# A change to a kernel

A Trainium2 kernel in raw Bass. Each change is traced through the code before it is run; then its result is given, and at the end why.

## The inputs

The reference program's inputs, by name, type and shape:

~~~text
x: float32 [6250, 256]
src: int32 [200000]
dst: int32 [200000]
L0_gnn_w1: float32 [256, 256]
L0_gnn_b1: float32 [256]
L0_gnn_g1: float32 [256]
L0_gnn_bt1: float32 [256]
L0_gnn_wg: float32 [512, 512]
L0_gnn_bg: float32 [512]
L0_gnn_gg: float32 [512]
L0_gnn_btg: float32 [512]
L0_gnn_w2: float32 [256, 512]
L0_gnn_b2: float32 [256]
L0_gnn_g2: float32 [256]
L0_gnn_bt2: float32 [256]
L0_ffn_Wr: float32 [256, 8]
L0_ffn_br: float32 [8]
L0_ffn_W1: float32 [8, 256, 256]
L0_ffn_b1: float32 [8, 256]
L0_ffn_g1: float32 [8, 256]
L0_ffn_be1: float32 [8, 256]
L0_ffn_m1: float32 [8, 256]
L0_ffn_v1: float32 [8, 256]
L0_ffn_W2: float32 [8, 256, 256]
L0_ffn_b2: float32 [8, 256]
L0_ffn_g2: float32 [8, 256]
L0_ffn_be2: float32 [8, 256]
L0_ffn_m2: float32 [8, 256]
L0_ffn_v2: float32 [8, 256]
L0_ffn_Wo: float32 [8, 256, 256]
L0_ffn_bo: float32 [8, 256]
~~~

## The kernel

This version passes the check below. Parts that the changes do not touch are left out, as marked.

~~~python
from contextlib import ExitStack
import numpy as np
import concourse.bass as bass
from concourse import mybir
F32 = mybir.dt.float32
F32R = mybir.dt.float32r
BF16 = mybir.dt.bfloat16
I32 = mybir.dt.int32
ALU = mybir.AluOpType
ACT = mybir.ActivationFunctionType
AXX = mybir.AxisListType.X
P = 128
N = 6250
C = 256
KC = C // P
E = 200000
NE = 8
NT = -(-N // P)
TPC = 7
NCH = NT // TPC
CW = TPC * P
NP = NT * P
TAIL = N - (NT - 1) * P
CUT = 512
PIECES = ((0, CUT), (CUT, CW - CUT))
LASTP = ((0, CUT), (CUT, CW - CUT - (NP - N)))
HW = CW // 2
NG = 7
# ... lines 29 to 34 stand in the diff
PSLOT = STEPS - NPE
PG = ROUNDS - 2
# ... lines 37 to 42 stand in the diff
HCOL = NG * NG
EPS = 1e-5
BN_EPS = 0.001
# ... lines 46 to 49 left out
EW = 3 * KC * C
PW = EW // 2
STEPN = NE * (NT // TPC)
assert NCH * TPC == NT and WIN * P >= E and (P - 1) * WIN < E and HR * HCOL >= WIN and HR == 4 * NE == PG and PG * NPE == P and SLOTS * NG == NT
class Plan:
# ... lines 55 to 58 left out
    def region(self, *names_sizes):
        at, out = self.base, {}
        for name, size in names_sizes:
            out[name] = at
            at += -(-size // 64) * 64
            assert at <= self.top, (name, at, self.top)
        return out, at
    def at(self, name, shape, dtype, offset):
        return self.nc.alloc_sbuf_tensor_at(name, shape, dtype, offset=offset)
def build(nc, io):
    ctx = ExitStack()
    with ctx:
        plan = Plan(nc)
        spare = []
        def sem(name):
            return spare.pop() if spare else ctx.enter_context(nc.semaphore(name))
        def wait(eng, s, value):
            eng.wait_ge(s, value)
        res_d = nc.dram_tensor("res_d", (NP, C), F32, kind="Internal").ap()
        runs = nc.dram_tensor("runs", (N + P * WIN, C), F32, kind="Internal").ap()
        wsp = nc.dram_tensor("wsp", (NE, P, 2 * EW), F32, kind="Internal").ap()
        srcT_d = nc.dram_tensor("srcT_d", (PG, NPE * P), F32, kind="Internal").ap()
        MAT = KC * NP * 4
        small = [("ident", P * 4), ("vecs", 2048), ("stats", 4 * 2 * NCH * 6 * 4), ("fine", 2048),
                 ("pos", NT * 4)]
# ... lines 84 to 151 left out
        def layer_stats(dve, arr, c, s_done):
# ... lines 153 to 158 left out
            dve.sem_inc(s_done, 1)
# ... lines 160 to 163 left out
        places = sub(free0, ("zT", MAT), ("gT", 2 * MAT), ("ring", 0), ("src", WIN * 4), ("pen", WIN * 4), ("oh", SLOTS * NPE * P * 4),
# ... lines 165 to 168 left out
        ring = plan.at("ring", [P, STEPS, C], F32, places["zT"])
        src_i = plan.at("src_i", [P, WIN], I32, places["src"])
        pen = plan.at("pen", [P, WIN], F32, places["pen"])
# ... lines 172 to 199 left out
        ones = plan.at("ones", [P, P], F32, p2["ones"])
# ... lines 201 to 206 left out
        nodeneg = plan.at("nodeneg", [P, NT], F32, p2["nodeneg"])
# ... lines 208 to 218 left out
        s_x = [sem(f"s_x{c}") for c in range(NCH)]
        s_vec, s_w1, s_rg, s_rb, s_dst = sem("s_vec"), sem("s_w1"), sem("s_rg"), sem("s_rb"), sem("s_dst")
        s_zero, s_idn, s_w1s, s_wh, s_wl, s_bb, s_sgn = (sem("s_" + k) for k in "zero idn w1s wh wl bb sgn".split())
        s_mv, s_sd, s_rs, s_h0, s_T, s_hi, s_lo = (sem("s_" + k) for k in "mv sd rs h0 T hi lo".split())
        s_Z, s_z, s_xr, s_store = sem("s_Z"), sem("s_z"), sem("s_xr"), sem("s_store")
        s_bnd, s_src = sem("s_bnd"), sem("s_src")
        s_bnv, s_bsd = sem("s_bnv"), sem("s_bsd")
# ... lines 226 to 233 left out
        def bn_moments(dve, blocks, s_var):
# ... lines 235 to 237 left out
            dve.sem_inc(s_var, 1)
# ... lines 239 to 250 left out
        def bn_sqrt(act, blocks, s_var, s_sqrt, nth):
            act.wait_ge(s_var, nth)
            act.activation(bsd[:, 0:blocks], bmv[:, 0:blocks, 1], ACT.Sqrt, bias=dv("eps")).then_inc(s_sqrt, 1)
        def rows(dram, c, last):
            return dram[bass.ds(c * CW, CW), :].rearrange("(t p) n -> p t n", p=P)
        with nc.Block() as block:
            @block.sync
            def _(sp):
                sp.dma_start(w1r[:], io["w1T"]).then_inc(s_w1, 16)
                sp.dma_start(rowg[:], io["rows"][0:1, :].rearrange("a n -> (a n)").partition_broadcast(P)).then_inc(s_rg, 16)
                sp.dma_start(x_all[:, 0:TPC, :], rows(io["x"], 0, False)).then_inc(s_x[0], 16)
                sp.dma_start(b1r[:], io["rows"][1:2, :].rearrange("a n -> (a n)").partition_broadcast(P)).then_inc(s_rb, 16)
                sp.dma_start(vecs[:, 0:nvec], io["vecs"]).then_inc(s_vec, 16)
                for c in range(1, NCH - 1):
                    sp.dma_start(x_all[:, c * TPC:(c + 1) * TPC, :], rows(io["x"], c, False)).then_inc(s_x[c], 16)
                a = (NCH - 1) * CW
                sp.wait_ge(s_zero, 1)
                sp.dma_start(x_all[:, NT - TPC:NT - 1, :],
                             io["x"][a:a + (TPC - 1) * P, :].rearrange("(t p) n -> p t n", p=P)).then_inc(s_x[NCH - 1], 16)
                sp.dma_start(x_all[0:TAIL, NT - 1, :], io["x"][N - TAIL:N, :]).then_inc(s_x[NCH - 1], 16)
# ... lines 271 to 284 left out
            def _(pool):
# ... lines 286 to 294 left out
                pool.memset(ones[:], 1.0).then_inc(s_idn, 1)
# ... lines 296 to 303 left out
                pool.tensor_tensor(x_all[:, 0:TPC, :], x_all[:, 0:TPC, :], h0c[:], ALU.add).then_inc(s_xr, 1)
                pool.wait_ge(s_src, 48)
            @block.scalar
            def _(act):
                def root(c):
                    act.wait_ge(s_mv, c + 1)
                    act.activation(sd1, mv1[:, :, 1], ACT.Sqrt, bias=dv("eps")).then_inc(s_sd, 1)
# ... lines 311 to 313 left out
                def hi(c):
                    act.wait_ge(s_T, c + 1)
                    act.activation(h0h[c % 2][:], psk(), ACT.Copy).then_inc(s_hi, 1)
                def z_out(c):
                    act.wait_ge(s_Z, c + 1)
                    act.activation(z_all(c).rearrange("p t n -> p (t n)"), banks(4, 4)[:, 0:TPC * C], ACT.Copy).then_inc(s_z, 1)
                act.wait_ge(s_w1s, 1)
                act.activation(w1h[:], w1r[:], ACT.Copy).then_inc(s_wh, 1)
# ... lines 322 to 339 left out
            def _(dve):
                dve.memset(x_all[96:P, NT - 1, :], 0.0).then_inc(s_zero, 1)
# ... lines 342 to 347 left out
                def norm(c):
# ... lines 349 to 354 left out
                    dve.sem_inc(s_rs, 1)
# ... lines 356 to 391 left out
                dve.sem_inc(s_w1s, 1)
# ... lines 393 to 415 left out
                dve.tensor_scalar(dv("sgn"), dv("sgn"), 2.0, -1.0, ALU.mult, ALU.add)
                dve.drain()
                dve.tensor_tensor(dv("tmp")[:, 0:2], dv("sgn"), vec("g1"), ALU.mult)
                for c in range(NCH - 2):
# ... lines 420 to 426 left out
                    elif c < 4:
                        digits(c - 1)
            @block.tensor
            def _(pe):
# ... lines 431 to 439 left out
                def mm(c):
# ... lines 441 to 443 left out
                    for t in range(TPC):
                        o, cols = banks(4, 4)[:, t * C:(t + 1) * C], slice(t * P, (t + 1) * P)
                        pe.matmul(o, one2[:], bb[:], start=True, stop=False)
                        r = three(pe, o, [((h0h[c % 2][:, k, cols], h0l[c % 2][:, k, cols]), (w1h[:, k, :], w1l[:, k, :])) for k in range(KC)],
# ... lines 448 to 454 left out
                    mm(c)
                    if c + 2 < NCH:
                        turn(c + 2)
# ... lines 458 to 467 stand in the diff
        war = plan.at("war", [P, KC, 512], F32, w["wa"])
        wbq = plan.at("wbq", [P, KC, 512], F32, w["wb"])
        wah = plan.at("wah", [P, KC, 512], F32R, w["wah"])
        wal = plan.at("wal", [P, KC, 512], F32R, w["wal"])
        zs = [plan.at(f"zs{j}", [P, 2, KC, CUT], F32R, at) for j, at in enumerate((w["zs0"], w["zs1"], w["wa"]))]
        w = sub(places["oh"], ("tailT", KC * P * 4), ("scan", KC * P * 4), ("fix", C * 4), ("rowx", 3 * P * 4))
        tailT = plan.at("tailT", [P, KC, P], F32, w["tailT"])
        scan = plan.at("scan", [P, KC, P], F32, w["scan"])
        fix = plan.at("fix", [P, C], F32, w["fix"])
# ... lines 477 to 492 stand in the diff
            for i in range(PG):
                body(i, i % 2, (i // 2, i % 2) if i < 2 * NE else None)
        def piece_of(n):
            a, w = PIECES[n % 2]
            return n // 2, a, w
        def turned(n):
# ... lines 499 to 504 stand in the diff
            @block.gpsimd
# ... lines 506 to 514 stand in the diff
                                                    ).then_inc(s_g[g], 16)
            @block.scalar
            def _(act):
                def picks_out(i):
                    two = (4, 2)[i % 2]
                    act.wait_ge(s_acc0, i + 1)
# ... lines 521 to 546 stand in the diff
                                   ids[:, bass.ds(h, 1), :].rearrange("p a n -> p (a n)"), ACT.Copy).then_inc(s_idp, 1)
                def body(i, h, piece):
                    hots(i, h, 0)
                    if i:
                        picks_out(i - 1)
                    if i < PG - 1:
                        if i:
                            wait(act, s_ohd, ND * i)
                        numbers(i + 1, 1 - h)
# ... lines 556 to 565 stand in the diff
                for c in range(NCH):
                    act.activation(z_hi(c), z_all(c), ACT.Copy).then_inc(s_zh, 1)
                bn_sqrt(act, KC, s_bnv, s_bsd, 1)
# ... lines 569 to 571 left out
                def columns(n, k):
                    act.wait_ge(s_tt, 4 * NCH + KC * n + k + 1)
                    _, _, w = piece_of(n)
                    for a in range(2):
                        r = act.activation(zs[n % 3][:, a, k, 0:w], ps[:, turned(n) + a, 0:w], ACT.Copy)
                    r.then_inc(s_tev, 1)
                def sums(n, m):
                    c, a, w = piece_of(n)
# ... lines 580 to 586 stand in the diff
                result(PG)
                act.wait_ge(s_wa, 32)
                act.wait_ge(s_wd, 1)
                for k in range(KC):
                    r = act.activation(wah[:, k, :], war[:, k, :], ACT.Copy, scale=dv("a1", k))
# ... lines 592 to 599 left out
            def _(sp):
                sp.wait_ge(s_srcS, 1)
                sp.dma_start(srcT_d.rearrange("g (s w) -> (g s) w", w=P), srcTs[:]).then_inc(s_srcD, 16)
                sp.wait_ge(s_srcD, 16)
# ... lines 604 to 621 stand in the diff
                        wait(sp, s_ids, 16 * i + 16)
                        if not first:
                            wait(sp, s_oha, NA * i)
# ... lines 625 to 648 stand in the diff
                    if k in GO:
# ... lines 650 to 663 stand in the diff
                    wait(dve, s_cnt, NG * i + g + 1)
                    at = HCOL * i + g * NG
                    dve.tensor_tensor(oh_lo[:], lo16[:, bass.ds(at, NG)].unsqueeze(2).to_broadcast([P, NG, P]),
                                      io_lo.unsqueeze(1).to_broadcast([P, NG, P]), ALU.is_equal)
                def high_hots(i, g):
                    at = HCOL * i + g * NG
                    dve.tensor_tensor(oh_hi[:], hi16[:, bass.ds(at, NG)].unsqueeze(2).to_broadcast([P, NG, NT]),
# ... lines 671 to 677 stand in the diff
                    dve.tensor_tensor(z_lo(c), z_all(c), z_hi(c).bitcast(F32), ALU.subtract).then_inc(s_zl, 1)
                def z_stats(c, last):
                    for m in range(KC):
# ... lines 681 to 683 left out
                def body(i, h, piece):
                    first = isinstance(i, int) and i == 0
                    wait(dve, s_idp, i + 1)
                    for g in range(NG):
                        k = GO[g]
# ... lines 689 to 691 left out
                        one_hot(i, h, g, BD[0])
                        chain(i, k + 1)
                        one_hot(i, h, g, BD[1])
                        chain(i, k + 2)
                        one_hot(i, h, g, BD[2])
# ... lines 697 to 700 left out
                        for k in range(GO[g] + 5, GO[g + 1]):
# ... lines 702 to 704 left out
                        if g == 3 and piece is not None:
                            low(i)
                dve.tensor_copy(srcf[:].rearrange("p (g s) -> p g s", s=NPE),
                                src_i[:, STEPS:STEPS * (PG + 1)].rearrange("p (g s) -> p g s", s=STEPS)[:, :, PSLOT:STEPS]).then_inc(s_srcf, 1)
# ... lines 709 to 712 left out
                dve.tensor_copy(io_hi, iota[:, 0:NT])
                dve.tensor_scalar(nodeneg[:], node_i[:], -1.0, None, ALU.mult)
                dve.drain()
                dve.sem_inc(s_bnd, 1)
# ... lines 717 to 725 left out
                dve.tensor_tensor(dv("bgx"), vec("bg"), ps[:, 1, 256:256 + GM], ALU.add).then_inc(s_bgx, 1)
                dve.tensor_tensor(war[:], war[:], wbq[:], ALU.subtract).then_inc(s_wd, 1)
                dve.wait_ge(s_c1, 1)
                dve.tensor_copy(count, ps[:, 0, 0:NT]).then_inc(s_c2, 1)
# ... lines 730 to 764 left out
                dve.tensor_scalar(has[:, 0:1], node[:, 0:1], float(WIN), float(N - 1), ALU.mult, ALU.add)
                dve.drain()
                dve.tensor_tensor(has[:, 0:1], has[:, 0:1], first_len, ALU.add)
# ... lines 768 to 770 left out
                dve.sem_inc(s_c4, 1)
                for k in range(GO[3], STEPS):
                    chain(PG, k)
                for k in range(STEPS):
                    chain(PG + 1, k)
            @block.tensor
            def _(pe):
                def counts(t):
                    wait(pe, s_oh, t + 1)
                    for n in range(NG):
                        r = pe.matmul(ps[:, 0, 0:NT], oh_lo[:, n, :], oh_hi[:, n, :], start=False, stop=False, skip_group_check=True)
                    r.then_inc(s_cnt, 1)
                def turn_back(i):
                    two = (4, 2)[i % 2]
                    pe.wait_ge(s_accS, i + 1)
                    for b in range(NPE):
                        for k in range(KC):
                            r = pe.transpose(ps[:, two + b // 2, b % 2 * C + k * P:b % 2 * C + (k + 1) * P],
                                             accT[:, k, b * P:(b + 1) * P], ident[:])
                    r.then_inc(s_back, 1)
                def picked(i):
                    two = (4, 2)[i % 2]
                    if i >= 2:
                        wait(pe, s_pe, i - 1)
                    for g in range(0, NG):
                        if i == 0:
                            wait(pe, s_zl, g + 1)
                        counts(NG * i + g)
# ... lines 799 to 813 stand in the diff
                        r = pe.matmul(ps[:, two + k, 0:2], zr[:], zr[:, 0:2], start=False, stop=True, skip_group_check=True)
                    r.then_inc(s_acc0, 1)
# ... lines 816 to 822 stand in the diff
                            u = 4 * c + 2 * m + j
                            if u >= 2:
                                pe.wait_ge(s_tst, u - 1)
# ... lines 826 to 831 left out
                counts(NG * HR)
                turn_back(PG - 1)
                pe.matmul(ps[:, 0, 0:NT], zr[:], zr[:, 0:NT], start=False, stop=True, skip_group_check=True).then_inc(s_c1, 1)
                def columns(n, k):
                    c, a, w = piece_of(n)
                    if n == 2 and k == 0:
                        pe.wait_ge(s_pe, PG)
# ... lines 839 to 845 left out
                def sums(n, m):
# ... lines 847 to 851 left out
                    cols = slice(m * P, (m + 1) * P)
                    three(pe, ps[:, 4 + m, 0:w],
                          [((wah[:, k, cols], wal[:, k, cols]), (zs[n % 3][:, 0, k, 0:w], zs[n % 3][:, 1, k, 0:w])) for k in range(KC)],
# ... lines 855 to 866 left out
                pe.matmul(ps[:, 0, 128:128 + NT], ones[:], cnt[:, 0, :], start=True, stop=True).then_inc(s_c3, 1)
# ... lines 868 to 877 left out
        s_fg, s_fx = sem("s_fg"), sem("s_fx")
        with nc.Block() as block:
            @block.vector
            def _(dve):
# ... lines 882 to 898 left out
                for k in range(KC):
                    r = dve.tensor_tensor(tailT[:, k, 1:P], scan[:, k, 0:P - 1], take_pen[:, 0:P - 1], ALU.add)
# ... lines 901 to 905 left out
            def _(pe):
                for k in range(KC):
                    r = pe.transpose(ps[:, 4, k * P:(k + 1) * P], ring[:, STEPS - 1, k * P:(k + 1) * P], ident[:])
# ... lines 909 to 914 left out
            def _(pool):
                pool.indirect_dma_start(fix[:], None, runs, bass.IndirectOffsetOnAxis(ap=fixi[:], axis=0)).then_inc(s_fg, 16)
                pool.wait_ge(s_p2d, 1)
                pool.indirect_dma_start(runs, bass.IndirectOffsetOnAxis(ap=fixi[:], axis=0), fix[:], None).then_inc(s_fx, 16)
                pool.wait_ge(s_fx, 16)
        q = sub(places["ring"], ("w2h", 4 * C * 4), ("w2l", 4 * C * 4), ("wbh", KC * 512 * 4), ("wbl", KC * 512 * 4),
# ... lines 921 to 923 left out
        gm = plan.at("gm", [P, NT, C], F32, places["zT"])
# ... lines 925 to 930 left out
        s_wb, s_wbh, s_wbl, s_w2, s_w2h, s_w2l = sem("s_wb"), sem("s_wbh"), sem("s_wbl"), sem("s_w2"), sem("s_w2h"), sem("s_w2l")
        s_gm = [sem(f"s_gm{t}") for t in range(TPC)]
        s_T3, s_mh, s_ml, s_G, s_gev = (sem("s3_" + k) for k in "T mh ml G gev".split())
        with nc.Block() as block:
            @block.sync
            def _(sp):
                sp.dma_start(wbr[:], io["wgT"][:, KC:2 * KC, :]).then_inc(s_wb, 16)
                sp.dma_start(w2r[:], io["w2T"]).then_inc(s_w2, 16)
                sp.wait_ge(s_wb, 16)
                sp.wait_ge(s_w2, 16)
# ... lines 941 to 946 stand in the diff
                        pool.indirect_dma_start(gm[:, c * TPC + t, :], None, runs,
                                                bass.IndirectOffsetOnAxis(ap=pos_i[:, c * TPC + t:c * TPC + t + 1], axis=0)).then_inc(s_gm[t], 16)
            @block.scalar
            def _(act):
                act.wait_ge(s_wb, 16)
                act.activation(wbh[:], wbr[:], ACT.Copy).then_inc(s_wbh, 1)
                act.wait_ge(s_w2, 16)
                act.activation(w2h[:], w2r[:], ACT.Copy).then_inc(s_w2h, 1)
                for c in range(NCH):
                    for b, (a, w) in enumerate(PIECES):
                        act.wait_ge(s_T3, 2 * c + b + 1)
                        for k in range(KC):
                            r = act.activation(mh[:, c % 2, k, a:a + w], psk()[:, k, a:a + w], ACT.Copy, scale=dv("a1", k))
# ... lines 960 to 963 left out
            def _(dve):
                dve.sem_inc(s_gev, 2)
# ... lines 966 to 976 left out
                def g_out(c, m):
                    dve.wait_ge(s_G, 2 * (GM * c + m) + 2)
                    gs = gT[:, c, m, :]
                    dve.tensor_tensor(gs, banks(4 + 2 * (m % 2), 2)[:, 0:CW], gs, ALU.add).then_inc(s_gev, 1)
# ... lines 981 to 1014 left out
                dve.sem_inc(s_bnv, 1)
                bn_affine(dve, GM, vec("gg"), vec("btg"), dv("ag"), dv("cg"), s_bsd, 2)
            @block.tensor
            def _(pe):
                def turn(c):
                    for t0, t1 in ((0, 4), (4, TPC)):
# ... lines 1021 to 1024 left out
                        r.then_inc(s_T3, 1)
                def sums(c, m):
                    pe.wait_ge(s_gev, GM * c + m + 1)
                    cols = slice(m * P, (m + 1) * P)
# ... lines 1029 to 1051 left out
        s_u, s_up, s_uh, s_ul, s_O, s_oev, s_uk, s_ulk = (sem("s4_" + k) for k in "u up uh ul O oev uk ulk".split())
        NH = 2 * NCH
        with nc.Block() as block:
# ... lines 1055 to 1059 left out
            def _(act):
                def gelu(n, k):
                    c, j = n // 2, n % 2
                    return act.activation(u[:, j, k, :], gT[:, c, k, j * HW:(j + 1) * HW], ACT.Gelu_apprx_tanh,
                                          bias=dv("cg", k), scale=dv("ag", k))
                for k in range(GM):
                    gelu(0, k).then_inc(s_uk, 1)
                for n in range(1, NH):
# ... lines 1068 to 1073 left out
                    act.activation(uh[:, n % 2, 0:2, :], u[:, n % 2, 0:2, :], ACT.Copy).then_inc(s_uh, 1)
# ... lines 1075 to 1082 left out
            def _(dve):
                dve.sem_inc(s_ul, 2)
                dve.sem_inc(s_oev, 2)
# ... lines 1086 to 1106 left out
                dve.sem_inc(s_ul, 1)
# ... lines 1108 to 1114 left out
            def _(pe):
                pe.sem_inc(s_O, 2)
                for k in range(GM):
                    pe.wait_ge(s_ulk, k + 1)
                    for m in range(KC):
                        cols = slice(m * P, (m + 1) * P)
# ... lines 1121 to 1123 left out
                for n in range(1, NH):
# ... lines 1125 to 1127 left out
                    for m in range(KC):
                        cols = slice(m * P, (m + 1) * P)
# ... lines 1130 to 1137 left out
        fw = plan.at("fw", [P, 3, 2, 3, KC, C], F32R, q["fw"])
# ... lines 1139 to 1146 left out
        h2h = plan.at("h2h", [P, KC, CW], F32R, q["h2h"])
        h2l = plan.at("h2l", [P, KC, CW], F32R, q["h2l"])
# ... lines 1149 to 1159 left out
        s_wr, s_z, s_v, s_V, s_x1, s_mv2, s_sd2, s_hn, s_N, s_nh, s_nl, s_L, s_lg, s_LT, s_lc, s_sub, s_exp, s_w = (
            sem("s5_" + k) for k in "wr z v V x1 mv2 sd2 hn N nh nl L lg LT lc sub exp w".split())
        s_sh, s_sl, s_wT, s_wTs, s_B, s_y0, s_wrh, s_wrl, s_bos, s_bol, s_bo, s_fsd, s_fs = (
            sem("s5_" + k) for k in "sh sl wT wTs B y0 wrh wrl bos bol bo fsd fs".split())
        s_mm, s_ev, s_hl6, s_acc, s_l3, s_outx = (sem("s6_" + k) for k in "mm ev hl acc l3 outx".split())
        s_res = [sem(f"s5_res{k}") for k in range(3)]
        s_rx = [ctx.enter_context(nc.semaphore(f"s5_rx{k}")) for k in range(3)]
        s_fw = [sem(f"s6_fw{k}") for k in range(3)]
        s_out = [sem(f"s6_out{k}") for k in range(3)]
# ... lines 1169 to 1176 left out
        with nc.Block() as block:
            @block.sync
            def _(sp):
                def residual(c):
                    sp.dma_start(y[:, c % 3, :, :], rows(res_d, c, False)).then_inc(s_res[c % 3], 16)
                def weights(n):
                    sp.dma_start(fw[:, n % 3, :, :, :, :].rearrange("p a j k n -> p (a j k n)").bitcast(F32), wsp[n % NE]).then_inc(s_fw[n % 3], 16)
                residual(0)
                sp.dma_start(wr[:], io["Wr"]).then_inc(s_wr, 16)
                sp.dma_start(br[:], io["br"]).then_inc(s_wr, 16)
# ... lines 1187 to 1191 left out
                for j in range(3):
                    sp.dma_start(bo[j * SLOT:j * SLOT + NE, :], io["bo"]).then_inc(s_bo, 16)
                for n in range(STEPN):
                    c, e = divmod(n, NE)
                    if c < LAST and e == NE - 1:
                        sp.wait_ge(s_acc, TPC * (n + 1))
                        sp.dma_start(rows(io["out"], c, False), y[:, c % 3, :, :]).then_inc(s_out[c % 3], 16)
# ... lines 1199 to 1206 left out
                sp.dma_start(io["out"][a:a + 4 * P, :].rearrange("(t p) n -> p t n", p=P), y[:, LAST % 3, 0:4, :]).then_inc(s_outx, 16)
# ... lines 1208 to 1210 left out
                sp.dma_start(io["out"][N - TAIL:N, :], y[0:TAIL, LAST % 3, TPC - 1, :]).then_inc(s_outx, 16)
# ... lines 1212 to 1215 left out
            def _(pool):
                pool.memset(bo[:], 0.0).then_inc(s_z, 1)
                pool.memset(stack[:].bitcast(F32), 0.0).then_inc(s_z, 1)
                for c in range(1, NCH):
                    pool.wait_ge(s_res[c % 3], 16 * (c // 3 + 1))
                    if c < NCH - 1:
                        pool.dma_start(y[:, c % 3, :, :], rows(io["x"], c, False), accum_op=ALU.add).then_inc(s_rx[c % 3], 16)
                    else:
                        a = c * CW
                        pool.dma_start(y[:, c % 3, 0:TPC - 1, :], io["x"][a:a + (TPC - 1) * P, :].rearrange("(t p) n -> p t n", p=P),
                                       accum_op=ALU.add).then_inc(s_rx[c % 3], 16)
                        pool.dma_start(y[0:TAIL, c % 3, TPC - 1, :], io["x"][N - TAIL:N, :], accum_op=ALU.add).then_inc(s_rx[c % 3], 16)
# ... lines 1228 to 1230 left out
            def _(act):
# ... lines 1232 to 1237 left out
                def root(c):
                    act.wait_ge(s_mv2, c + 1)
                    act.activation(sd1, mv1[:, :, 1], ACT.Sqrt, bias=dv("eps")).then_inc(s_sd2, 1)
                def norm_hi(c, h):
                    t0, t1 = BHALF[h]
                    act.wait_ge(s_N, 2 * c + h + 1)
                    act.activation(hnh[:, c % 2, :, t0 * P:t1 * P], ps[:, 6:8, 0:(t1 - t0) * P], ACT.Copy).then_inc(s_nh, 1)
                def logits_out(c):
                    act.wait_ge(s_L, c + 1)
                    act.activation(lgT[:], banks(6, 2)[0:NE, 0:CW], ACT.Identity, bias=br[:]).then_inc(s_lg, 1)
# ... lines 1248 to 1250 left out
                def stack_hi(c):
# ... lines 1252 to 1255 left out
                    act.activation(stack[:, :, SLOT:SLOT + NE], w3(c), ACT.Copy).then_inc(s_sh, 1)
                def turned(c):
# ... lines 1258 to 1260 left out
                    act.activation(wT[:], banks(6, 2)[0:KSTACK, 0:CW], ACT.Copy).then_inc(s_wTs, 1)
                def evac(l, layer, e, hi):
                    sc, bi = (("fs1", "fc1"), ("fs2", "fc2"))[layer]
                    for m in range(KC):
# ... lines 1265 to 1267 left out
                        act.activation(av[:, m, :], block_banks(m), ACT.Relu, bias=dv(bi, 2 * e + m), scale=dv(sc, 2 * e + m)).then_inc(s_ev, 1)
                        act.drain()
                        act.activation(hi[:, m, :], av[:, m, :], ACT.Copy).then_inc(s_ev, 1)
                act.activation(dv("fsd"), vecs[:, off["v1"][0]:off["v1"][0] + 32], ACT.Sqrt, bias=dv("epsb")).then_inc(s_fsd, 1)
                v_in(0)
                act.wait_ge(s_wr, 32)
                act.activation(wrh[:], wr[:], ACT.Copy).then_inc(s_wrh, 1)
# ... lines 1275 to 1283 left out
                act.activation(bos[:], bo[:], ACT.Copy).then_inc(s_bos, 1)
# ... lines 1285 to 1309 left out
            def _(dve):
                def x_one(c, h):
# ... lines 1312 to 1319 left out
                    dve.tensor_tensor(yh, cols67((t1 - t0) * C), yh, ALU.add).then_inc(s_x1, 1)
                def measure(c):
# ... lines 1322 to 1328 left out
                    dve.sem_inc(s_mv2, 1)
# ... lines 1330 to 1362 left out
                def bias_in(c, h):
# ... lines 1364 to 1367 left out
                    dve.tensor_tensor(yh, cols67((t1 - t0) * C), yh, ALU.add).then_inc(s_y0, 1)
# ... lines 1369 to 1372 left out
                def weighted(n, i):
                    c, e = divmod(n, NE)
                    dve.wait_ge(s_l3, n * NPAIR + i + 1)
                    for t in range(*PAIRS[i]):
                        yt = y[:, c % 3, t, :]
                        dve.scalar_tensor_tensor(out=yt, in0=ps[:, 4 + i % 2, (t % 2) * C:(t % 2 + 1) * C],
                                                 scalar=wv[:, c % 2, t * NE + e:t * NE + e + 1], in1=yt,
                                                 op0=ALU.mult, op1=ALU.add).then_inc(s_acc, 1)
# ... lines 1381 to 1392 left out
                dve.sem_inc(s_fs, 1)
# ... lines 1394 to 1446 left out
            def _(pe):
# ... lines 1448 to 1495 left out
                def bias(c, h):
# ... lines 1497 to 1504 left out
                        r = pe.matmul(banks(6, 2)[:, (t - t0) * C:(t - t0 + 1) * C], wT[:, t * P:(t + 1) * P], bos[:], start=True, stop=True)
                    r.then_inc(s_B, 1)
                def layer(n, j, m, src_h, src_l):
# ... lines 1508 to 1514 stand in the diff
                    c, e = divmod(n, NE)
                    pe.wait_ge(s_fw[n % 3], 16 * (n // 3 + 1))
                    pe.wait_ge(s_nl, 2 * c + 2)
# ... lines 1518 to 1525 left out
                def L3(n):
                    pe.wait_ge(s_hl6, 4 * n + 4)
                    b = n % 3
                    for i, (t0, t1) in enumerate(PAIRS):
                        if i >= 2:
                            pe.wait_ge(s_acc, n * TPC + PAIRS[i - 2][1])
                        elif n:
                            pe.wait_ge(s_acc, (n - 1) * TPC + PAIRS[i + 2][1])
                        for t in range(t0, t1):
# ... lines 1535 to 1543 stand in the diff
                turn_n(0, 0)
                turn_n(0, 1)
                L1(0)
                logits(0)
                for n in range(STEPN):
# ... lines 1549 to 1565 left out
                    if e == 2:
                        bias(c, 0)
# ... lines 1568 to 1570 left out
                    if e == 2:
                        bias(c, 1)
VECS = [("b1", 2), ("g1", 2), ("bt1", 2), ("bg", 4), ("gg", 4), ("btg", 4), ("b2", 2), ("g2", 2), ("bt2", 2),
        ("fb1", 16), ("fg1", 16), ("fbe1", 16), ("fm1", 16), ("v1", 16), ("v2", 16), ("fb2", 16), ("fg2", 16), ("fbe2", 16), ("fm2", 16)]
def kernel(**inputs):
# ... lines 1576 to 1578 left out
    def cols(v):
# ... lines 1580 to 1587 left out
    data = {
        "x": a["x"], "src": a["src"], "dst": a["dst"],
        "vecs": np.concatenate([cols(named[n]) for n, _ in VECS], axis=1),
        "rows": np.stack([named["g1"].reshape(-1), named["b1"].reshape(-1)]),
        "w1T": blocks(a[g + "w1"].T), "wgT": blocks(a[g + "wg"].T), "w2T": blocks(a[g + "w2"].T),
        "Wr": blocks(a[f + "Wr"]), "br": a[f + "br"].reshape(NE, 1), "bo": a[f + "bo"],
# ... lines 1594 to 1596 left out
    io = {k: nc.dram_tensor("in_" + k, v.shape, I32 if v.dtype.kind == "i" else F32, kind="ExternalInput").ap() for k, v in data.items()}
    io["out"] = nc.dram_tensor("out", (N, C), F32, kind="ExternalOutput").ap()
# ... lines 1599 to 1601 left out
~~~

## The check

Each version is built for the chip and then run in the instruction-level simulator with its race detector on. The run must end, and the outputs must be finite and agree with the reference within bounds. A version can fail by a data race, a semaphore race, a deadlock, NaN or inf, wrong values, a read of memory that it has not written, or a refusal by the build. The simulator fills memory that was never written with NaN and refuses most reads of bytes that still belong to an earlier tile.

## Change 1, to the kernel above

~~~diff
--- before.py
+++ after.py
@@ -29,6 +29,9 @@
 GS = (7, 7, 7, 7, 6, 6, 6)
 GO = tuple(sum(GS[:g]) for g in range(NG + 1))
 STEPS = GO[NG]
+SG = (0, 2, 4, 6, 7)
+NS = len(SG) - 1
+SO = tuple(GO[g] for g in SG)
 ROUNDS = 34
 WIN = ROUNDS * STEPS
 NPE = 4
@@ -37,6 +40,7 @@
 SLOTS = 7
 BD = (1, 3, 5)
 BA = (0, 2, 4, 6)
+FREED = (1, 1, 1, 2, 2, 3, 3)
 GM = 4
 LASTW = E - (P - 1) * WIN
 HR = 32
@@ -458,10 +462,11 @@
         oh = plan.at("oh", [P, SLOTS, NPE * P], F32R, places["oh"])
         ids = plan.at("ids", [P, 2, NPE * P], F32, p2["ids"])
         srcf = plan.at("srcf", [P, PG * NPE], F32, places["part_hi"] + P * 4)
-        part = plan.at("part", [P, PW], F32, places["part"])
-        part_hi = plan.at("part_hi", [P, PW], F32R, places["part_hi"])
+        accT = plan.at("accT", [P, KC, NPE * P], F32, places["part"])
+        both = plan.at("both", [P, 2, PW], F32, places["part"] + 4096)
+        part, part_hi = both[:, 0, :], both[:, 1, :].bitcast(F32R)
         srcTs = plan.at("srcTs", [P, P], F32, places["part"])
-        accT = plan.at("accT", [P, KC, NPE * P], F32, places["part"] + PW * 4)
+        assert places["part_hi"] == places["part"] + 4096 + PW * 4 and KC * NPE * P * 4 == 4096
         w = sub(places["oh"], ("wa", KC * 512 * 4), ("wb", KC * 512 * 4), ("wah", KC * 512 * 4), ("wal", KC * 512 * 4),
                 ("zs0", 2 * KC * CUT * 4), ("zs1", 2 * KC * CUT * 4))
         assert w["zs1"] + 2 * KC * CUT * 4 <= p2["ids"] and 2 * KC * CUT * 4 == 2 * KC * 512 * 4
@@ -477,16 +482,16 @@
         rowx = plan.at("rowx", [P, 3, P], F32, w["rowx"])
         fixi = plan.at("fixi", [P, 1], I32, p2["fixi"])
         s_g = [sem(f"s_g{k}") for k in range(NG)]
-        s_st = [sem(f"s_st{k}") for k in range(NG)]
+        s_st = [sem(f"s_st{k}") for k in range(NS)]
         s_ids, s_ch, s_oh, s_cnt = sem("s_ids"), sem("s_ch"), sem("s_oh"), sem("s_cnt")
         s_accS, s_back = sem("s_accS"), sem("s_back")
-        s_ohd, s_oha, s_ohf, s_ab, s_pe, s_acc0, s_idp = sem("s_ohd"), sem("s_oha"), sem("s_ohf"), sem("s_ab"), sem("s_pe"), sem("s_acc0"), sem("s_idp")
+        s_ohd, s_oha, s_ohf, s_pe, s_acc0, s_idp = sem("s_ohd"), sem("s_oha"), sem("s_ohf"), sem("s_pe"), sem("s_acc0"), sem("s_idp")
         s_tt, s_tst, s_tev, s_zh, s_zl, s_srcf, s_srcT, s_srcS, s_srcD = sem("s_tt"), sem("s_tst"), sem("s_tev"), sem("s_zh"), sem("s_zl"), sem("s_srcf"), sem("s_srcT"), sem("s_srcS"), sem("s_srcD")
         s_row, s_c1, s_c2, s_c3, s_c4, s_c5, s_c6, s_c7, s_p2d = (sem(f"s_c{k}_") for k in range(9))
         s_wa, s_wd, s_bgx, s_bgxp, s_wah, s_wal, s_A, s_aev = (sem("s2_" + k) for k in "wa wd bgx bgxp wah wal A aev".split())
         s_part, s_xh, s_xl, s_xs = sem("s_part"), sem("s_xhi"), sem("s_xlo"), sem("s_xst")
         NPIECE = 2 * NCH
-        ND, NA = NG * len(BD), NG * len(BA)
+        ND, NA, NF = NG * len(BD), 2 * NG, 3 * NG
         def run_rows(step, n):
             return runs[N:, :].rearrange("(p w) n -> p (w n)", w=WIN)[:, bass.ds(step * C, n * C)]
         def rounds(body):
@@ -499,6 +504,10 @@
             return 4 if n < 2 else 2
         def by_pool(i, g):
             return GS[g] - (NPE if g == NG - 1 and 1 <= i <= PG else 0)
+        def begun(i, j):
+            return 2 * (NS * i + j) + 1
+        def ended(i, j):
+            return 2 * (NS * i + j) + 2
         def gathered(i, g):
             return 16 * sum(by_pool(j, g) for j in range(i + 1))
         with nc.Block() as block:
@@ -506,9 +515,10 @@
             def _(pool):
                 for i in range(ROUNDS):
                     for g in range(NG):
-                        if i:
-                            pool.wait_ge(s_st[g], 16 * i)
-                            pool.wait_ge(s_ch, STEPS * (i if g == NG - 1 else i - 1) + GO[g + 1] % STEPS + 1)
+                        if i and g in SG:
+                            j = SG.index(g)
+                            pool.wait_ge(s_st[j], 16 * i)
+                            pool.wait_ge(s_ch, begun(i - 1, j + 1))
                         for k in range(GO[g], GO[g] + by_pool(i, g)):
                             pool.indirect_dma_start(ring[:, k, :], None, runs[0:N, :],
                                                     bass.IndirectOffsetOnAxis(ap=src_i[:, STEPS * i + k:STEPS * i + k + 1], axis=0)
@@ -521,26 +531,25 @@
                     act.activation(accT[:].rearrange("p k n -> p (k n)"), banks(two, 2), ACT.Copy).then_inc(s_accS, 1)
                 def result(i):
                     two = (4, 2)[(i - 1) % 2]
-                    act.wait_ge(s_st[NG - 1], 16 * i)
-                    act.wait_ge(s_ch, STEPS * i + 1)
+                    act.wait_ge(s_st[NS - 1], 16 * i)
+                    act.wait_ge(s_ch, begun(i, 0))
                     act.wait_ge(s_back, i)
                     act.activation(ring[:, PSLOT:STEPS, :].rearrange("p s n -> p (s n)"), banks(two, 2), ACT.Copy).then_inc(s_pe, 1)
                 def distance(i, h, g, v):
-                    wait(act, s_ohf, NT * i + SLOTS * g + v + 1)
-                    act.activation(oh[:, v, :], ids[:, bass.ds(h, 1), :].rearrange("p a n -> p (a n)"), ACT.Abs,
-                                   bias=nodeneg[:, bass.ds(SLOTS * g + v, 1)]).then_inc(s_ab, 1)
-                def one_hot(i, g, j, v):
-                    wait(act, s_ab, NA * i + len(BA) * g + j + 1)
-                    act.activation(oh[:, v, :], oh[:, v, :].bitcast(F32), ACT.Relu, bias=ones[:, 0:1], scale=-1.0).then_inc(s_oha, 1)
+                    wait(act, s_ohf, NF * i + 3 * g + FREED[v])
+                    act.activation(oh[:, v, :], ids[:, h, :], ACT.Abs, bias=nodeneg[:, SLOTS * g + v:SLOTS * g + v + 1])
+                def one_hot(v):
+                    return act.activation(oh[:, v, :], oh[:, v, :].bitcast(F32), ACT.Relu, bias=ones[:, 0:1], scale=-1.0)
                 def high(i):
                     wait(act, s_part, 16 * i + 16)
-                    act.activation(part_hi[:], part[:], ACT.Copy).then_inc(s_xh, 1)
+                    act.activation(part_hi, part, ACT.Copy).then_inc(s_xh, 1)
                 def hots(i, h, g):
-                    distance(i, h, g, BA[0])
-                    for j in range(1, len(BA)):
+                    for j in (0, 2):
                         distance(i, h, g, BA[j])
-                        one_hot(i, g, j - 1, BA[j - 1])
-                    one_hot(i, g, len(BA) - 1, BA[-1])
+                        distance(i, h, g, BA[j + 1])
+                        act.drain()
+                        one_hot(BA[j])
+                        one_hot(BA[j + 1]).then_inc(s_oha, 1)
                 def numbers(i, h):
                     wait(act, s_ids, 16 * i + 16)
                     act.activation(ps[:, bass.ds(6 + h, 1), :].rearrange("p a n -> p (a n)"),
@@ -556,10 +565,11 @@
                     hots(i, h, 1)
                     if piece is not None:
                         high(i)
-                    hots(i, h, 2)
+                    for g in range(2, 5):
+                        hots(i, h, g)
                     if i:
                         result(i)
-                    for g in range(3, NG):
+                    for g in range(5, NG):
                         hots(i, h, g)
                 act.wait_ge(s_srcT, 1)
                 act.activation(srcTs[:], ps[:, 6, 0:P], ACT.Copy).then_inc(s_srcS, 1)
@@ -580,7 +590,7 @@
                     act.wait_ge(s_A, GM * n + m + 1)
                     act.activation(gT[:, c, m, a:a + w], ps[:, 4 + m, 0:w], ACT.Identity, bias=dv("bgx", m)).then_inc(s_aev, 1)
                 picks_out(PG - 1)
-                act.wait_ge(s_xs, 32 * 2 * NE)
+                act.wait_ge(s_xs, 16 * 2 * NE)
                 for n in range(2):
                     for k in range(KC):
                         columns(n, k)
@@ -604,18 +614,17 @@
                 def columns(i, h):
                     sp.dma_start(ids[:, bass.ds(h, 1), :].rearrange("p a n -> p (a n)"),
                                  srcT_d[bass.ds(i, 1), :].rearrange("a n -> (a n)").partition_broadcast(P)).then_inc(s_ids, 16)
-                def store(i, g):
-                    wait(sp, s_ch, STEPS * i + GO[g + 1])
-                    sp.dma_start(run_rows(STEPS * i + GO[g], GS[g]),
-                                 ring[:, GO[g]:GO[g + 1], :].rearrange("p s n -> p (s n)")).then_inc(s_st[g], 16)
+                def store(i, j):
+                    wait(sp, s_ch, ended(i, j))
+                    sp.dma_start(run_rows(STEPS * i + SO[j], SO[j + 1] - SO[j]),
+                                 ring[:, SO[j]:SO[j + 1], :].rearrange("p s n -> p (s n)")).then_inc(s_st[j], 16)
                 def fetch(i, q, h):
                     if i:
-                        wait(sp, s_xs, 32 * i)
-                    sp.dma_start(part[:], io["Wx"][q, :, h * PW:(h + 1) * PW]).then_inc(s_part, 16)
+                        wait(sp, s_xs, 16 * i)
+                    sp.dma_start(part, io["Wx"][q, :, h * PW:(h + 1) * PW]).then_inc(s_part, 16)
                 def keep(i, q, h):
                     wait(sp, s_xl, i + 1)
-                    for a, t in ((0, part_hi[:].bitcast(F32)), (1, part[:])):
-                        sp.dma_start(wsp[q, :, a * EW + h * PW:a * EW + (h + 1) * PW], t).then_inc(s_xs, 16)
+                    sp.dma_start(wsp[q].rearrange("p (a n) -> p a n", a=2)[:, :, h * PW:(h + 1) * PW], both[:]).then_inc(s_xs, 16)
                 def body(i, h, piece):
                     first = isinstance(i, int) and i == 0
                     if not (isinstance(i, int) and i == PG - 1):
@@ -625,24 +634,24 @@
                         columns(i + 1, 1 - h)
                     if piece is not None:
                         fetch(i, *piece)
-                    for g in range(NG):
-                        store(i, g)
-                        if g == 4 and piece is not None:
+                    for j in range(NS):
+                        store(i, j)
+                        if j == 2 and piece is not None:
                             keep(i, *piece)
                 columns(0, 0)
                 with nc.allow_non_contiguous_dma(reason="127 single elements, once"):
                     sp.dma_start(rowi[0:1, 0:P - 1], bass.AP(io["dst"].tensor, WIN - 1, [[0, 1], [WIN, P - 1]])).then_inc(s_row, 16)
                     sp.dma_start(rowi[0:1, P:2 * P - 1], bass.AP(io["dst"].tensor, WIN, [[0, 1], [WIN, P - 1]])).then_inc(s_row, 16)
                 rounds(body)
-                sp.wait_ge(s_xs, 32 * 2 * NE)
+                sp.wait_ge(s_xs, 16 * 2 * NE)
                 sp.wait_ge(s_acc0, PG)
                 sp.dma_start(war[:], io["wgT"][:, 0:KC, :]).then_inc(s_wa, 16)
                 sp.dma_start(wbq[:], io["wgT"][:, KC:2 * KC, :]).then_inc(s_wa, 16)
                 for i in (PG, PG + 1):
-                    for g in range(NG):
-                        store(i, g)
-                for g in range(NG):
-                    sp.wait_ge(s_st[g], 16 * ROUNDS)
+                    for j in range(NS):
+                        store(i, j)
+                for j in range(NS):
+                    sp.wait_ge(s_st[j], 16 * ROUNDS)
             @block.vector
             def _(dve):
                 def chain(i, k):
@@ -650,14 +659,15 @@
                         dve.wait_ge(s_g[GO.index(k)], gathered(i, GO.index(k)))
                     if k == PSLOT and 1 <= i <= PG:
                         dve.wait_ge(s_pe, i)
-                    if STEPS * i + k:
-                        dve.wait_ge(s_ch, STEPS * i + k)
+                    dve.drain()
                     before = k - 1 if k else (0 if i == 0 else STEPS - 1)
-                    dve.scalar_tensor_tensor(out=ring[:, k, :], in0=ring[:, before, :],
-                                             scalar=pen[:, STEPS * i + k:STEPS * i + k + 1], in1=ring[:, k, :],
-                                             op0=ALU.add, op1=ALU.max).then_inc(s_ch, 1)
+                    r = dve.scalar_tensor_tensor(out=ring[:, k, :], in0=ring[:, before, :],
+                                                 scalar=pen[:, STEPS * i + k:STEPS * i + k + 1], in1=ring[:, k, :],
+                                                 op0=ALU.add, op1=ALU.max)
+                    if k in SO or k + 1 in SO:
+                        r.then_inc(s_ch, 1)
                 def one_hot(i, h, g, v):
-                    wait(dve, s_ohf, NT * i + SLOTS * g + v + 1)
+                    wait(dve, s_ohf, NF * i + 3 * g + FREED[v])
                     dve.tensor_scalar(oh[:, v, :], ps[:, bass.ds(6 + h, 1), :].rearrange("p a n -> p (a n)"),
                                       nodef[:, SLOTS * g + v:SLOTS * g + v + 1], None, ALU.is_equal).then_inc(s_ohd, 1)
                 def low_hots(i, g):
@@ -671,7 +681,7 @@
                                       io_hi.unsqueeze(1).to_broadcast([P, NG, NT]), ALU.is_equal).then_inc(s_oh, 1)
                 def low(i):
                     wait(dve, s_xh, i + 1)
-                    dve.scalar_tensor_tensor(out=part[:], in0=part[:], scalar=1.0, in1=part_hi[:].bitcast(F32),
+                    dve.scalar_tensor_tensor(out=part, in0=part, scalar=1.0, in1=part_hi.bitcast(F32),
                                              op0=ALU.mult, op1=ALU.subtract).then_inc(s_xl, 1)
                 def row_low(c):
                     dve.wait_ge(s_zh, c + 1)
@@ -799,15 +809,16 @@
                         for v in range(SLOTS):
                             if v in BD:
                                 wait(pe, s_ohd, ND * i + len(BD) * g + BD.index(v) + 1)
-                            else:
-                                wait(pe, s_oha, NA * i + len(BA) * g + BA.index(v) + 1)
+                            elif BA.index(v) % 2 == 0:
+                                wait(pe, s_oha, NA * i + 2 * g + BA.index(v) // 2 + 1)
                             for k in range(KC):
                                 cols = slice(k * P, (k + 1) * P)
                                 pe.matmul(ps[:, two + k, :], z_hi(g)[:, v, cols], oh[:, v, :], start=g == 0 and v == 0, stop=False,
                                           skip_group_check=True)
                                 r = pe.matmul(ps[:, two + k, :], z_lo(g)[:, v, cols], oh[:, v, :], start=False,
                                               stop=False, skip_group_check=True)
-                            r.then_inc(s_ohf, 1)
+                            if v + 1 == SLOTS or FREED[v + 1] > FREED[v]:
+                                r.then_inc(s_ohf, 1)
                         if g == 1 and i:
                             turn_back(i - 1)
                     for k in range(KC):
@@ -816,7 +827,7 @@
                 pe.wait_ge(s_srcf, 1)
                 pe.transpose(ps[:, 6, 0:P], srcf[:], ident[:]).then_inc(s_srcT, 1)
                 pe.matmul(ps[:, 0, 0:NT], zr[:], zr[:, 0:NT], start=True, stop=False, skip_group_check=True)
-                pe.sem_inc(s_ohf, SLOTS)
+                pe.sem_inc(s_ohf, 3)
                 for c in range(NCH):
                     for m in range(KC):
                         for j, (a, w) in enumerate(PIECES):
@@ -941,6 +952,8 @@
             @block.gpsimd
             def _(pool):
                 for c in range(NCH):
+                    if c >= 2:
+                        pool.wait_ge(s_T3, 2 * (c - 1))
                     for t in range(TPC):
                         if c:
                             pool.wait_ge(s_gm[t], 16 * c)
@@ -1508,7 +1521,7 @@
                     cols = slice(m * P, (m + 1) * P)
                     for b, (a, w) in enumerate(PIECES):
                         r = three(pe, ps[:, 2 * m + b, 0:w],
-                                  [((fw[:, n % 3, 0, j, k, cols], fw[:, n % 3, 1, j, k, cols]), (src_h[:, k, a:a + w], src_l[:, k, a:a + w]))
+                                  [((fw[:, n % 3, 1, j, k, cols], fw[:, n % 3, 0, j, k, cols]), (src_h[:, k, a:a + w], src_l[:, k, a:a + w]))
                                    for k in range(KC)], True, True)
                     r.then_inc(s_mm, 1)
                 def L1(n):
@@ -1535,9 +1548,9 @@
                             st = slice(t * P, (t + 1) * P)
                             o = ps[:, 4 + i % 2, (t % 2) * C:(t % 2 + 1) * C]
                             for k in range(KC):
-                                pe.matmul(o, h2h[:, k, st], fw[:, b, 0, 2, k, :], start=k == 0, stop=False)
-                                pe.matmul(o, h2l[:, k, st], fw[:, b, 0, 2, k, :], start=False, stop=False)
-                                r = pe.matmul(o, h2h[:, k, st], fw[:, b, 1, 2, k, :], start=False, stop=k == KC - 1)
+                                pe.matmul(o, h2h[:, k, st], fw[:, b, 1, 2, k, :], start=k == 0, stop=False)
+                                pe.matmul(o, h2l[:, k, st], fw[:, b, 1, 2, k, :], start=False, stop=False)
+                                r = pe.matmul(o, h2h[:, k, st], fw[:, b, 0, 2, k, :], start=False, stop=k == KC - 1)
                         r.then_inc(s_l3, 1)
                 turn_v(0, 0)
                 turn_v(0, 1)
~~~

### Trace

1. Inventory, in diff order.
   - Constants: SG=(0,2,4,6,7), NS=4, SO=(0,14,28,40,46), FREED=(1,1,1,2,2,3,3).
   - SBUF: accT moves to the start of "part". `both` holds part and part_hi side by side.
   - Semaphores: s_st shrinks to 4, s_ab goes, NA=14, NF=21. begun/ended are added.
   - Pool: one wait pair per store group.
   - ACT: `result` uses begun. distance/one_hot run in pairs with a drain. `result` moves behind hots 4. The s_xs total changes.
   - SP: grouped stores, and one keep DMA of `both`.
   - DVE: chain drains instead of waiting on s_ch, and increments only at group edges. one_hot and low change operands or wait values.
   - PE: fewer s_oha waits, three s_ohf increments per group, seed 3.
   - Phase 3: Pool waits on s_T3.
   - Phase 6: fw halves 0 and 1 swap.

2. s_ch count. GO=(0,7,14,21,28,34,40,46), STEPS=46. `if k in SO or k + 1 in SO` fires at k=0,13,14,27,28,39,40,45, so 8 per round. begun(0,0)=1 is k=0, ended(0,0)=2 is k=13, begun(0,1)=3 is k=14, ended(0,3)=8 is k=45. begun(i-1,4)=8i+1 is step 0 of round i. For i=33, ended(33,3)=272=34*8. The numbering matches.

3. Does chain still see the previous step's row? Step k reads `ring[:, before, :]`, written by the preceding chain call, and the s_ch wait is gone. `dve.drain()` now stands directly before every step. The Trainium skill says DVE's own pipeline flush does not make a same-engine read-after-write safe, but it describes an explicit drain instruction as waiting until the engine is fully idle. That orders the read, and it also means that the increment of k=13 follows completion of steps 0 to 12.

4. Pool reuse of ring. At g=0 of round i, Pool waits for s_st[0]>=16i and begun(i-1,1), which is step 14 of round i-1. Slots 0..13 have then been stored, and the last reader of slot 13 has finished. Group g=1 has no wait of its own, but slots 7..13 lie inside that same span. g=2 and g=4 behave alike with steps 28 and 40. At g=6, begun(i-1,4) is step 0 of round i, the reader of slot 45. Could that be a cycle? Of Pool's gathers of round i, step 0 needs only s_g[0], issued earlier in the same Pool trip, so it is not. Round 1: g=6 waits for s_ch 9, and DVE reaches 9 after g=0's seven gathers.

5. Can increments of s_g or s_st overtake a wait? Round i+1's g=1 gathers issue after step 14 of round i, which lies behind DVE's wait on s_g[1] at k=7. Store (i,3) needs step 45 of round i, behind `dve.wait_ge(s_pe, i)` at k=42 for rounds 1 to 32, so ACT's s_st[3]>=16i has been met before the next 16 arrive. One store per group per round gives a final value of 16*34, as SP waits.

6. s_ohf. PE increments after v=2 (FREED[3]=2>1), v=4 and v=6: three per group. With seed 3, group G waits for 3G+FREED[v]. G=0 passes on the seed. G=1, v=0 waits for 4, reached after group 0's v=2; v=3 waits for 5, after v=4; v=6 waits for 6, after v=6. The last group G=223 (32*7-1) waits for at most 672, which group 222 supplies. Each slot's reader is at or before its increment, and matmuls complete in program order.

7. s_oha. Pair (0,2) is distance, distance, drain, Relu, Relu with one increment; pair (4,6) likewise. PE waits at v=0 for 14i+2g+1 and at v=4 for 14i+2g+2; v=2 and v=6 are covered by those same counts. Does the increment on slot 2 cover slot 0's Relu? The skill calls the ScalarE queue strict FIFO, and no wait separates the two. SP's `wait(sp, s_oha, NA * i)` with NA=14 means that all of round i-1's pairs are done. Every read of ids lies before a drain ahead of the final increment, so columns(i+1) may overwrite that half.

8. Removal of s_ab: it served only distance to Relu on ACT, now `act.drain()`. The static slices `ids[:, h, :]` and nodeneg select the same elements as before.

9. `result` after hots 4: can DVE block before ACT arrives? hots 4 needs PE group 3, whose DVE slots come at g=3. DVE's g=6 one-hots need PE group 5, hence hots 5, hence result(i). That needs s_st[3]>=16i (round i-1 finished), step 0 of round i, and turn_back(i-1), which PE issues after group 1 once picks_out(i-1) has run behind hots 0. None depends on g=6. The k=42 wait is therefore met.

10. SBUF sizes. PW=768, so 3072 B; accT is 2*512*4=4096 B. part lies at +4096..7168 and `both[:,1]` begins at +7168, which the assert requires to equal part_hi. The declared sizes are in left-out lines, but old accT at part+3072 also ended at +7168, which fits.

11. Moved overlays. srcTs now lies over accT. Its DMA read ends before `sp.wait_ge(s_srcD, 16)`, then columns(0) and s_ids follow; picks_out(0) writes accT only in body 1, after numbers(1), itself behind s_ids and later SP work. In the tail, wa..zs1 spread 32 KiB from oh, whose own size is 14336 B, so if "part" follows oh, wal and zs0 touch accT. columns(0,k) on ACT waits for PE transposes issued after turn_back(PG-1). wah follows result(PG), which waits for s_back PG. The write of wal is left out, but it needs wah to subtract. No printed write gets ahead of accT's last read.

12. fetch/high/low/keep. fetch(i) waits for s_xs 16i, high for s_part, low for s_xh, keep for s_xl. keep stores [128,2,768] from `both` into `wsp[q]` viewed [128,2,1536] and sliced by h: shapes agree. Sixteen pieces give 256=16*2*NE, used in both printed totals. Putting keep after store j=2 (step 39) is safe because low comes at DVE's g=3.

13. Value order. a=0 is now the low half and a=1 the high half. layer passes (fw 1, fw 0), that is high then low, as with (wah, wal). L3 uses h2h*high, h2l*high, h2h*low. Both printed users are swapped.

14. s_T3. At c=2 Pool waits for 2, turn(0)'s two increments; at c=6 for 10, turn(4). turn(c-2) needs only gathers issued earlier. No cycle appears.

15. Remaining unseen matter: the filling of `spare` is left out, so nothing can be decided there. Among printed lines the riskiest new access is Pool's unguarded g=1, 3, 5 gathers into ring. It is closed by `pool.wait_ge(s_ch, begun(i - 1, j + 1))` together with s_st[j] covering the whole span. No fault was found, so the forecast is that the version should pass.

Verdict before the run: it passes the check (chance of passing: 85 in 100).

### Result

The version passed the check. It also gave the right result on a Trainium2 chip.

## Why change 1 passed

A near version read memory that it had not written, or went out of bounds:

~~~text
RuntimeError: Attempt to read data for sbuf tensor both_1056 (id: 53) accessed memory that's potentially conflicting with
  - part_1054 (line 71, 
~~~

From that version to this one:

~~~diff
--- before.py
+++ after.py
@@ -464,7 +464,6 @@
         srcf = plan.at("srcf", [P, PG * NPE], F32, places["part_hi"] + P * 4)
         accT = plan.at("accT", [P, KC, NPE * P], F32, places["part"])
-        part = plan.at("part", [P, PW], F32, places["part"] + 4096)
-        part_hi = plan.at("part_hi", [P, PW], F32R, places["part_hi"])
         both = plan.at("both", [P, 2, PW], F32, places["part"] + 4096)
+        part, part_hi = both[:, 0, :], both[:, 1, :].bitcast(F32R)
         srcTs = plan.at("srcTs", [P, P], F32, places["part"])
         assert places["part_hi"] == places["part"] + 4096 + PW * 4 and KC * NPE * P * 4 == 4096
@@ -544,5 +543,5 @@
                 def high(i):
                     wait(act, s_part, 16 * i + 16)
-                    act.activation(part_hi[:], part[:], ACT.Copy).then_inc(s_xh, 1)
+                    act.activation(part_hi, part, ACT.Copy).then_inc(s_xh, 1)
                 def hots(i, h, g):
                     for j in (0, 2):
@@ -623,5 +622,5 @@
                     if i:
                         wait(sp, s_xs, 16 * i)
-                    sp.dma_start(part[:], io["Wx"][q, :, h * PW:(h + 1) * PW]).then_inc(s_part, 16)
+                    sp.dma_start(part, io["Wx"][q, :, h * PW:(h + 1) * PW]).then_inc(s_part, 16)
                 def keep(i, q, h):
                     wait(sp, s_xl, i + 1)
@@ -683,5 +682,5 @@
                 def low(i):
                     wait(dve, s_xh, i + 1)
-                    dve.scalar_tensor_tensor(out=part[:], in0=part[:], scalar=1.0, in1=part_hi[:].bitcast(F32),
+                    dve.scalar_tensor_tensor(out=part, in0=part, scalar=1.0, in1=part_hi.bitcast(F32),
                                              op0=ALU.mult, op1=ALU.subtract).then_inc(s_xl, 1)
                 def row_low(c):
~~~

The change could most easily have broken at `keep`, which now stores both halves in one DMA that reads `both[:]`. The line that keeps it right is `part, part_hi = both[:, 0, :], both[:, 1, :].bitcast(F32R)`: the fetch into `part`, the ACT copy into `part_hi` and the DVE subtraction all write the tensor that the DMA later reads.

The near version allocated `part` and `part_hi` as tensors of their own over the same bytes. With PW=768, `part` and `both[:, 0]` lie at +4096..+7168 from `places["part"]`, and the assert puts `part_hi` at +7168, where `both[:, 1]` starts. Addresses, waits and counts were unchanged, yet nothing had been written under the name `both`. The message names that pair: a read of `both_1056` conflicts with `part_1054`.

The deciding rule comes from the check's statement and the message: most reads of bytes that still belong to another tensor are refused, the DMA's read of `both` here among them. The near version on a chip is not run; its addresses and semaphores are the same, so a checker-only failure is likely.

Order holds too: `keep` waits for `s_xl`, `low` for `s_xh`, `high` for `s_part`, and the next `fetch` for `s_xs` at 16i.

The trace in hindsight. The forecast was right. Step 12 closes the order of fetch, high, low and keep, and step 10 the addresses, but neither asks under which name the bytes of `both` are written before the DMA reads them; the view line answers that, and the near run shows it matters. Step 11 does handle address sharing between `srcTs` and `accT`, by order. The recounts hold: 8 increments of `s_ch` per round and 272 in all, 672 as the highest value awaited on `s_ohf`, 256 as the final value of `s_xs`. Step 11 rests partly on left-out lines (the write of `wal`, the place of "part"), and step 15 leaves the `spare` refill open; the pass shows no fault there in the checked run.

To carry over. When a change merges two buffers so that one DMA reads both, check that the writers use views of the tensor being read: equal addresses and correct waits do not satisfy this checker if the bytes were written under another tensor's name.
